# VectorE program of the first group: placement of the gate and bias splits, the w1 low part and the later tiles' row statistics

A Trainium2 kernel in raw Bass, reviewed for correctness before it was run.

## The reference

~~~python
import numpy as np
import jax
import jax.numpy as jnp
def _softmax(x, axis=-1):
    return jax.nn.softmax(x, axis=axis)
def _gelu(x):
    return jax.nn.gelu(x, approximate=True)
def _silu(x):
    return jax.nn.silu(x)
def _sigmoid(x):
    return jax.nn.sigmoid(x)
def _layernorm(x, axis=-1, eps=1e-05):
    m = jnp.mean(x, axis=axis, keepdims=True)
    v = jnp.var(x, axis=axis, keepdims=True)
    return (x - m) / jnp.sqrt(v + eps)
def _scatter_add(tgt, idx, src, axis=0):
    return tgt.at[idx].add(src)
def _segment_sum(src, seg, n):
    return jax.ops.segment_sum(src, seg, n)
kernel_name = 'mk_xattn_ffn_d1_seqx_r8_8c0a59'
def setup_inputs(seed: int=0):
    np.random.seed(seed)
    _w = jnp.asarray
    def _rec_inputs():
        import jax
        import jax.numpy as jnp
        _rk = jax.random.key(seed)
        x = 2.818e-05 + 1 * jax.random.normal(jax.random.fold_in(_rk, 1), (32, 64, 128), jnp.float32)
        _lenS = 64 - jax.random.randint(jax.random.fold_in(_rk, 7), (32,), 0, max(1, 64 // 4) + 1, jnp.int32)
        _lenS2 = 64 - jax.random.randint(jax.random.fold_in(_rk, 8), (32,), 0, max(1, 64 // 4) + 1, jnp.int32)
        _ctx_1024P = jax.random.normal(jax.random.fold_in(_rk, 11), (32, 16, 128), jnp.float32)
        _ctx_1024c = jax.random.dirichlet(jax.random.fold_in(_rk, 511), 0.3 * jnp.ones((16,), jnp.float32), (32, 64))
        _ctx_1024t = jnp.einsum('bsk,bkd->bsd', _ctx_1024c, _ctx_1024P)
        _ctx_1024t = _ctx_1024t * jax.lax.rsqrt(jnp.mean(jnp.square(_ctx_1024t)) + 1e-12) * 0.953939
        ctx_1024 = -0.000392918 + 0.999932 * (_ctx_1024t + 0.3 * jax.random.normal(jax.random.fold_in(_rk, 611), (32, 64, 128), jnp.float32))
        return (x, ctx_1024)
    x, ctx_1024 = _rec_inputs()
    def _L0_xattn_setup():
        import jax, jax.numpy as jnp
        import numpy as np
        B, L, D = (8, 256, 128)
        key = jax.random.key(seed)
        k1, k2, k3 = jax.random.split(key, 3)
        enc_outputs = jax.random.normal(k1, (B, L, D), dtype=jnp.float32)
        x = jax.random.normal(k2, (B, L, D), dtype=jnp.float32)
        Wq = jax.random.normal(k3, (D, D), dtype=jnp.float32) * (1.0 / np.sqrt(D))
        return {'enc_outputs': enc_outputs, 'x': x, 'Wq': Wq}
    _L0_xattn_all = _L0_xattn_setup()
    _L0_xattn_in = {k: v for k, v in _L0_xattn_all.items() if k in ('Wq',)}
    del _L0_xattn_all
    def _L0_ffn_setup():
        import jax, jax.numpy as jnp
        import numpy as np
        TOP_K = 2
        N_EXPERTS = 8
        key = jax.random.key(seed)
        k_x, k_g, k_w1, k_w2 = jax.random.split(key, 4)
        B, S, d_in, d_hid, d_out, E = (8, 256, 128, 256, 128, N_EXPERTS)
        s_gate = float(np.sqrt(6.0 / (d_in + E)))
        s_w1 = float(np.sqrt(6.0 / (d_in + d_hid)))
        s_w2 = float(np.sqrt(6.0 / (d_hid + d_out)))
        x = jax.random.normal(k_x, (B, S, d_in), dtype=jnp.float32)
        gate_W = jax.random.uniform(k_g, (d_in, E), jnp.float32, -s_gate, s_gate)
        W1 = jax.random.uniform(k_w1, (E, d_in, d_hid), jnp.float32, -s_w1, s_w1)
        b1 = jnp.zeros((E, d_hid), jnp.float32)
        W2 = jax.random.uniform(k_w2, (E, d_hid, d_out), jnp.float32, -s_w2, s_w2)
        b2 = jnp.zeros((E, d_out), jnp.float32)
        return {'x': x, 'gate_W': gate_W, 'W1': W1, 'b1': b1, 'W2': W2, 'b2': b2}
    _L0_ffn_all = _L0_ffn_setup()
    _L0_ffn_in = {k: v for k, v in _L0_ffn_all.items() if k in ('gate_W', 'W1', 'b1', 'W2', 'b2')}
    del _L0_ffn_all
    return {'x': x, 'ctx_1024': ctx_1024, 'L0_xattn_Wq': _L0_xattn_in['Wq'], 'L0_ffn_gate_W': _L0_ffn_in['gate_W'], 'L0_ffn_W1': _L0_ffn_in['W1'], 'L0_ffn_b1': _L0_ffn_in['b1'], 'L0_ffn_W2': _L0_ffn_in['W2'], 'L0_ffn_b2': _L0_ffn_in['b2']}
def reference(x, ctx_1024, L0_xattn_Wq, L0_ffn_gate_W, L0_ffn_W1, L0_ffn_b1, L0_ffn_W2, L0_ffn_b2):
    import jax
    import jax.numpy as jnp
    def _L0_xattn_ref(enc_outputs, x, Wq):
        import jax, jax.numpy as jnp
        import numpy as np
        B, L, D = (8, 256, 128)
        d_k = x.shape[-1]
        q = jnp.einsum('bld,hd->blh', x, Wq)
        k = jnp.einsum('bld,hd->blh', enc_outputs, Wq)
        v = k
        scores = jnp.einsum('bqh,bkh->bqk', q, k) / jnp.sqrt(jnp.float32(d_k))
        Lq, Lk = (scores.shape[1], scores.shape[2])
        causal = jnp.tril(jnp.ones((Lq, Lk), dtype=bool))
        scores = jnp.where(causal, scores, -jnp.inf)
        attn = jax.nn.softmax(scores, axis=-1)
        return jnp.einsum('bqk,bkh->bqh', attn, v)
    def _L0_ffn_ref(x, gate_W, W1, b1, W2, b2):
        import jax, jax.numpy as jnp
        import numpy as np
        TOP_K = 2
        N_EXPERTS = 8
        E = W1.shape[0]
        d_in = x.shape[-1]
        d_out = W2.shape[-1]
        x_flat = x.reshape(-1, d_in)
        logits = x_flat @ gate_W
        gates = jax.nn.softmax(logits, axis=-1)
        tk_g, tk_i = jax.lax.top_k(gates, TOP_K)
        tk_g = tk_g / (jnp.sum(tk_g, axis=-1, keepdims=True) + 1e-08)
        cw = jnp.sum(jax.nn.one_hot(tk_i, E, dtype=x.dtype) * tk_g[..., None], axis=1)
        out = x_flat
        for e in range(E):
            h = jax.nn.relu(x_flat @ W1[e] + b1[e])
            out = out + cw[:, e:e + 1] * (h @ W2[e] + b2[e])
        return out.reshape(x.shape[:-1] + (d_out,))
    x = x + _L0_xattn_ref(ctx_1024, _layernorm(x, axis=-1), L0_xattn_Wq)
    x = x + _L0_ffn_ref(_layernorm(x, axis=-1), L0_ffn_gate_W, L0_ffn_W1, L0_ffn_b1, L0_ffn_W2, L0_ffn_b2)
    return x
_drawn_inputs = setup_inputs
def setup_inputs(seed=0):
    import zlib
    import numpy as np
    out = dict(_drawn_inputs(seed))
    spreads = {'L0_ffn_b1': (0.0, 0.296), 'L0_ffn_b2': (0.0, 0.1)}
    factors = {}
    for name, (base, spread) in spreads.items():
        noise = np.random.default_rng([zlib.crc32(name.encode()), seed]).standard_normal(out[name].shape)
        drawn = base * np.exp(spread * noise) if base else spread * noise
        out[name] = jnp.asarray(drawn.astype(out[name].dtype))
    for name, factor in factors.items():
        out[name] = (out[name] * factor).astype(out[name].dtype)
    return out
~~~

## The kernel before

This version passed the check below.

Parts that the change does not touch are left out, as marked.

~~~python
import concourse.bass as bass
from concourse import mybir
from contextlib import ExitStack
fp32 = mybir.dt.float32
fp16 = mybir.dt.float16
i32 = mybir.dt.int32
ALU = mybir.AluOpType
ACT = mybir.ActivationFunctionType
AX = mybir.AxisListType
class Chain:
    def __init__(self, engine, semaphore, base=0):
        self.engine, self.semaphore, self.base, self.count = engine, semaphore, base, 0
    def mark(self, instruction):
        instruction.then_inc(self.semaphore, 1)
        self.count += 1
    def wait(self):
        self.engine.wait_ge(self.semaphore, self.base + self.count)
    def link(self, instruction, meanwhile=None):
        self.mark(instruction)
        if meanwhile:
            meanwhile()
        self.wait()
def xattn_moe(nc, x, ctx, wq, gate_w, w1, b1, w2, b2, out):
    P = 128
    BATCH, SEQ, D = x.shape
    E, _, HID = w1.shape
    TOKENS = BATCH * SEQ
    TILES = TOKENS // P
    TG = 4
    GROUPS = TILES // TG
    GT = TG * P
    C = HID // P
    EPS = 1e-5
    SCALE = float(D) ** -0.5
    MASKED = 1e30
    SX, SW, SH = 16.0, 64.0, 16.0
    FULL = (0, 3, 6)
    FULL_LAST = (0, 7)
    HB = 2 * C
    Y_FREE = 2
    PAIRS = E // 2
# ... lines 42 to 52 left out
    with stack:
        def sb(name, shape, dt=fp32):
            return stack.enter_context(nc.sbuf_tensor(name, shape, dt))
        def bank(name):
            return stack.enter_context(nc.psum_tensor(name, [P, 512], fp32))
        def sem(name):
            return stack.enter_context(nc.semaphore(name))
# ... lines 60 to 63 left out
        b1_rows = sb("b1_rows", [E * C, P])
        b2_rows = sb("b2_rows", [NB2, D])
        w1_sb = sb("w1_sb", [P, E, HID])
        w2_sb = sb("w2_sb", [P, E, C, D])
# ... lines 68 to 78 left out
        w2_lo = sb("w2_lo", [P, E, C, D], fp16)
        gate_hi = sb("gate_hi", [P, E], fp16)
        gate_lo = sb("gate_lo", [P, E], fp16)
        b2_cat = sb("b2_cat", [NB2, D], fp16)
        stats = sb("stats", [P, TILES, 6])
        mv = sb("mv", [P, TILES, 2])
# ... lines 85 to 117 left out
        weight_catT = sb("weight_catT", [NB2, TG, P], fp16)
        x_hi = sb("x_hi", [P, GROUPS, GT], fp16)
        x_lo = sb("x_lo", [P, GROUPS, GT], fp16)
        h = sb("h", [P, HB, GT])
        h_hi = sb("h_hi", [P, HB, GT], fp16)
# ... lines 123 to 127 left out
        LOOP_BANKS = {"xnT": psA, "ctxT": psB, "gT": psC, "scores": psA, "probsT": psB, "uT": psC, "attn": psA,
                      "xfT": psB}
        own = [(psH[0], psH[1]), (psC, psD), (psA, psB), (psY[0], psY[1])]
        HEAD_BANKS = [{"xnT": i, "ctxT": j, "gT": j, "scores": i, "probsT": j, "uT": i, "attn": j, "xfT": i}
                      for i, j in own]
        LAST_BANKS = (psY[1], psA, psB, psC)
        ALL = range(TG)
        def n_is_last(g, e):
            return isinstance(g, int) and g * E + e == GROUPS * E - 1
        wq_in, small_in = sem("wq_in"), sem("small_in")
        x_in, ctx_in = [sem("x_in0"), sem("x_in_rest")], sem("ctx_in")
        w1_in = [sem(f"w1_in{p}") for p in range(PAIRS)]
        w2_in = [sem(f"w2_in{p}") for p in range(PAIRS)]
        out_done = sem("out_done")
        const_zero, const_ready = sem("const_zero"), sem("const_ready")
        prep_ps, gram_ready, wqT_ready = sem("prep_ps"), sem("gram_ready"), sem("wqT_ready")
        b1_ready, small_hi, small_lo = sem("b1_ready"), sem("small_hi"), sem("small_lo")
        w1hi_ready, w1lo_ready = sem("w1hi_ready"), sem("w1lo_ready")
        w2hi_ready, w2lo_ready = sem("w2hi_ready"), sem("w2lo_ready")
# ... lines 147 to 164 left out
        XN_T, GRAM, SCORES, MAX, EXPS, PROBS_T, CONTEXT, VALUES = 1, 2, 3, 3, 3, 5, 6, 7
        RESIDUAL, NORM2, XF_T, X_LO, LOGITS, GATE_TOP = 7, 8, 11, 11, 14, 14
        def head(stages, order=ALL):
            for wave in range(max(stages) + TG):
                for t in order:
# ... lines 170 to 178 left out
        def _(sp):
            sp.dma_start(x_sb[:, 0:TG, :], x_v[:, 0:TG, :]).then_inc(x_in[0], 16)
            sp.dma_start(ctx_sb[:, :, :], ctx_v[:, 0:TG, :]).then_inc(ctx_in, 16)
            def weights(p):
                e = slice(2 * p, 2 * p + 2)
                sp.dma_start(w1_sb[:, e, :], w1_v[:, e, :]).then_inc(w1_in[p], 16)
                sp.dma_start(w2_sb[:, e, :, :].rearrange("p e c n -> p (e c) n"),
                             w2_v[:, 2 * p * C:(2 * p + 2) * C, :]).then_inc(w2_in[p], 16)
            weights(0)
            sp.dma_start(x_sb[:, TG:, :], x_v[:, TG:, :]).then_inc(x_in[1], 16)
            sp.dma_start(gate_sb[:, :], gate_w).then_inc(small_in, 16)
            sp.dma_start(b1_rows[:, :], b1.rearrange("e (c p) -> (e c) p", p=P)).then_inc(small_in, 16)
            for q in range(3):
                sp.dma_start(b2_rows[32 * q:32 * q + E, :], b2).then_inc(small_in, 16)
            for p in range(1, PAIRS):
                weights(p)
# ... lines 195 to 200 left out
            next_context(1)
            for g in range(0, GROUPS - 2):
                next_context(g + 2)
                store(g)
            store(GROUPS - 2)
            for t in range(0, TG, 2):
                i = (GROUPS - 1) * TG + t
                sp.wait_ge(y_used, Y_FREE + GROUPS * E - 1 + t + 2)
                sp.dma_start(out_v[:, i:i + 2, :], acc[:, i:i + 2, :]).then_inc(out_done, 16)
            sp.wait_ge(out_done, 16 * (GROUPS - 1 + TG // 2))
        @block.tensor
        def _(pe):
            def transposes(bank, src, ts, ready, wait=lambda t: None):
                for t in ts:
                    wait(t)
                    nc.tensor.transpose(tiles(bank)[:, t, :], src[:, t, :], ident[:, :]).then_inc(ready, 1)
            def xn_transposes(a, ts, banks):
                transposes(banks["xnT"], xn, ts, xnT_ps, lambda t: pe.wait_ge(xn_ready, a * TG + t + 1))
            def ctx_transposes(a, ts, banks):
                transposes(banks["ctxT"], ctx_sb, ts, ctxT_ps)
            def gram_product(a, ts, banks):
                pe.wait_ge(xnT_ready, a * TG + ts[-1] + 1)
                cols = slice(ts[0] * P, (ts[-1] + 1) * P)
                nc.tensor.matmul(banks["gT"][:, cols], gram[:, :], xnT[:, ts[0]:ts[-1] + 1, :], start=True,
                                 stop=True).then_inc(gT_ps, len(ts))
# ... lines 226 to 231 left out
            def probs_transposes(a, ts, banks):
                transposes(banks["probsT"], probs, ts, probsT_ps, lambda t: pe.wait_ge(probs_ready, a * TG + t + 1))
            def context_product(a, ts, banks):
                pe.wait_ge(probsT_ready, a * TG + ts[-1] + 1)
# ... lines 236 to 243 left out
            def xf_transposes(a, ts, banks):
                transposes(banks["xfT"], xf, ts, xfT_ps, lambda t: pe.wait_ge(xf_ready, a * TG + t + 1))
            def logit_product(a):
                pe.wait_ge(xlo_ready, (a + 1) * TG)
                for t in range(TG):
                    o = psC[:, t * E:(t + 1) * E]
                    hi, lo = (v[:, a, t * P:(t + 1) * P] for v in (x_hi, x_lo))
                    nc.tensor.matmul(o, hi, gate_hi[:, :], start=True, stop=False)
                    nc.tensor.matmul(o, hi, gate_lo[:, :], start=False, stop=False)
                    last = nc.tensor.matmul(o, lo, gate_hi[:, :], start=False, stop=True)
                last.then_inc(logits_ps, 1)
            cat_ps = psD[0:NB2, 0:TG * P // 2].bitcast(fp16).rearrange("p (t n) -> p t n", n=P)
            def cat_transposes(g):
                pe.wait_ge(cat_ready, g + 1)
                for t in range(TG):
                    last = nc.tensor.transpose(cat_ps[:, t, :], weight_cat[:, t, :], ident16[:, :])
                last.then_inc(catT_ps, 1)
            def b2_product(g):
                pe.wait_ge(catT_ready, g + 1)
                for t in range(TG):
                    last = nc.tensor.matmul(tiles(psD)[:, t, :], weight_catT[:, t, :], b2_cat[:, :],
                                            start=True, stop=True)
                last.then_inc(b2_ps, 1)
            def hidden_product(g, e):
                u = (g * E + e) * C
# ... lines 269 to 271 left out
                for c in range(C):
                    pe.wait_ge(h_ready, u + c - 1)
                    w = slice(c * P, (c + 1) * P)
                    nc.tensor.matmul(psH[c][:, :], w1_hi[:, e, w], x_hi[:, g, :], start=True, stop=False)
                    nc.tensor.matmul(psH[c][:, :], w1_hi[:, e, w], x_lo[:, g, :], start=False, stop=False)
                    nc.tensor.matmul(psH[c][:, :], w1_lo[:, e, w], x_hi[:, g, :], start=False,
                                     stop=True).then_inc(z_ps, 1)
            def output_product(g, e):
# ... lines 280 to 290 left out
                for t in range(TG):
                    o = LAST_BANKS[t][:, 0:D] if last_expert else tiles(psY[i])[:, t, :]
                    tok = slice(t * P, (t + 1) * P)
                    for c in range(C):
                        first, final = c == 0, c == C - 1
                        if is_split(g, e):
                            nc.tensor.matmul(o, h_hi[:, C * i + c, tok], w2_hi[:, e, c, :], start=first, stop=False)
                            nc.tensor.matmul(o, h_hi[:, C * i + c, tok], w2_lo[:, e, c, :], start=False, stop=False)
                            last = nc.tensor.matmul(o, h_lo[:, C * i + c, tok], w2_hi[:, e, c, :], start=False, stop=final)
                        else:
                            last = nc.tensor.matmul(o, h[:, C * i + c, tok], w2_sb[:, e, c, :], start=first,
                                                    stop=final)
                    if last_expert:
                        last.then_inc(y_ps, 1)
                if not last_expert:
                    last.then_inc(y_ps, 1)
            def group(g, attention):
                a, banks = g + 1, LOOP_BANKS
# ... lines 309 to 311 left out
                def gram_step():
                    pe.wait_ge(below_ready, a)
                    gram_product(a, ALL, banks)
                steps = [(CAT_T, lambda: cat_transposes(g)), (B2_PRODUCT, lambda: b2_product(g))]
                if attention:
                    steps += [(XN_T, lambda: xn_transposes(a, ALL, banks)), (XN_T, ctx_step),
                              (GRAM, gram_step),
                              (SCORES, lambda: score_product(a, ALL, banks)),
                              (PROBS_T, lambda: probs_transposes(a, ALL, banks)),
                              (CONTEXT, lambda: context_product(a, ALL, banks)), (VALUES, lambda: value_product(a, ALL, banks)),
                              (XF_T, lambda: xf_transposes(a, ALL, banks)), (LOGITS, lambda: logit_product(a))]
                for e in range(E):
                    if e < E - 1:
# ... lines 325 to 329 left out
                    run(steps, 2 * e + 1)
            pe.wait_ge(const_ready, 1)
            pe.wait_ge(wq_in, 16)
            nc.tensor.matmul(psY[1][:, 0:D], wq_sb[:, :], wq_sb[:, :], start=True, stop=True)
# ... lines 334 to 344 left out
            def stage(product):
                return lambda t: product(0, [t], HEAD_BANKS[t])
            head({0: both_transposes, 1: first_gram, 2: stage(score_product), 3: stage(probs_transposes),
                  4: stage(context_product), 5: stage(value_product), 9: stage(xf_transposes)})
            pe.wait_ge(x1_ready, 2)
            pe.wait_ge(small_in, 16 * 5)
            nc.tensor.transpose(psD[:, 0:E * C], b1_rows[:, :], ident[0:E * C, 0:E * C]).then_inc(prep_ps, 1)
            pe.wait_ge(w1lo_ready, 1)
            for t in range(TG):
                pe.wait_ge(xlo_ready, t + 1)
                tok = slice(t * P, (t + 1) * P)
                for c in range(C):
                    w = slice(c * P, (c + 1) * P)
                    nc.tensor.matmul(psH[c][:, tok], w1_hi[:, 0, w], x_hi[:, 0, tok], start=True, stop=False)
                    nc.tensor.matmul(psH[c][:, tok], w1_hi[:, 0, w], x_lo[:, 0, tok], start=False, stop=False)
                    last = nc.tensor.matmul(psH[c][:, tok], w1_lo[:, 0, w], x_hi[:, 0, tok], start=False, stop=True)
                    if t == TG - 1:
                        last.then_inc(z_ps, 1)
            pe.wait_ge(small_lo, 1)
            logit_product(0)
            for g in range(0, GROUPS - 1):
                group(g, True)
            group(GROUPS - 1, False)
        @block.scalar
        def _(act):
            def copy(dst, src, ready, scale=1.0):
                nc.scalar.activation(dst, src, ACT.Copy, scale=scale).then_inc(ready, 1)
            def evacuate(dst, bank, ps, ready, scale=1.0):
                def step(a, ts, banks):
                    act.wait_ge(ps, a * TG + ts[-1] + 1)
                    v = slice(ts[0], ts[-1] + 1)
                    nc.scalar.activation(dst[:, v, :], tiles(banks[bank])[:, v, :], ACT.Copy,
                                         scale=scale).then_inc(ready, len(ts))
# ... lines 378 to 388 left out
            def x_hi_part(a, ts, banks):
                act.wait_ge(xfT_ps, a * TG + ts[-1] + 1)
                cols = slice(ts[0] * P, (ts[-1] + 1) * P)
                nc.scalar.activation(x_hi[:, a, cols], banks["xfT"][:, cols], ACT.Copy,
                                     scale=SX).then_inc(xhi_ready, len(ts))
# ... lines 394 to 400 left out
            def hidden_relu(g, e):
                n = g * E + e
                for c in range(C):
                    act.wait_ge(z_ps, n * C + c + 1)
                    scale = SH / (SX * SW) if is_split(g, e) else 1.0
                    bias = b1T[:, int(is_split(g, e)), e * C + c:e * C + c + 1]
                    if is_split(g, e):
# ... lines 408 to 410 left out
            def group(g, attention):
                a = g + 1
                steps = [(CAT_T, lambda: cat_out(g))]
                banks = LOOP_BANKS
                if attention:
                    steps += [(XN_T, lambda: xn_out(a, ALL, banks)), (XN_T, lambda: ctx_out(a, ALL, banks)),
                              (GRAM, lambda: gram_out(a, ALL, banks)), (EXPS, lambda: softmax(a, ALL, banks)),
                              (PROBS_T, lambda: probs_out(a, ALL, banks)),
                              (CONTEXT, lambda: context_out(a, ALL, banks)),
                              (XF_T, lambda: x_hi_part(a, ALL, banks)), (GATE_TOP, lambda: gate_exps(a))]
                for e in range(E):
                    if e < E - 1:
# ... lines 423 to 428 left out
            def w1_hi_part(p):
                act.wait_ge(w1_in[p], 16)
                copy(w1_hi[:, 2 * p:2 * p + 2, :], w1_sb[:, 2 * p:2 * p + 2, :], w1hi_ready, scale=SW)
            def w2_hi_part(p):
                act.wait_ge(w2_in[p], 16)
                copy(w2_hi[:, 2 * p:2 * p + 2, :, :], w2_sb[:, 2 * p:2 * p + 2, :, :], w2hi_ready, scale=SW)
            act.wait_ge(prep_ps, 1)
            copy(gram[:, :], psY[1][:, 0:D], gram_ready, scale=-SCALE)
# ... lines 437 to 440 left out
            def stage(step):
                return lambda t: step(0, [t], HEAD_BANKS[t])
            def second_weights(t):
                if t == 0:
                    w1_hi_part(1)
                    w2_hi_part(1)
            head({0: both_out, 1: stage(gram_out), 2: stage(softmax), 3: stage(probs_out),
                  4: stage(context_out), 8: second_weights, 9: stage(x_hi_part)})
            act.wait_ge(prep_ps, 2)
            nc.scalar.activation(b1T[:, 0, :], psD[:, 0:E * C], ACT.Copy, scale=SX * SW)
            copy(b1T[:, 1, :], psD[:, 0:E * C], b1_ready, scale=SH)
            act.wait_ge(b1_ready, 1)
# ... lines 453 to 457 left out
            w2_hi_part(3)
            for g in range(0, GROUPS - 1):
                group(g, True)
            group(GROUPS - 1, False)
        @block.gpsimd
        def _(pool):
# ... lines 464 to 467 left out
            nc.gpsimd.affine_select(out=ident[:, :], in_=ident[:, :], compare_op=ALU.not_equal, fill=1.0, base=0,
                                    pattern=[[-1, P]], channel_multiplier=1).then_inc(const_ready, 1)
            nc.gpsimd.affine_select(out=ident16[:, :], in_=ident16[:, :], compare_op=ALU.not_equal, fill=1.0,
                                    base=0, pattern=[[-1, P]], channel_multiplier=1).then_inc(const_zero, 1)
# ... lines 472 to 478 left out
            nc.gpsimd.memset(restart[:, :, 0:1], 0.0)
            nc.gpsimd.memset(half[:, :], -0.5).then_inc(const_ready, 1)
            nc.gpsimd.memset(weight_cat[:, :, :], 0.0).then_inc(const_ready, 1)
            nc.gpsimd.memset(b2_cat[:, :], 0.0).then_inc(const_ready, 1)
            pool.wait_ge(const_ready, 4)
            def attention_rstd(a, ts):
                v = slice(ts[0], ts[-1] + 1)
                pool.wait_ge(var2_ready, a * TG + ts[-1] + 1)
                nc.gpsimd.tensor_tensor(rstd2[:, v], var2[:, v], half[:, v], ALU.pow).then_inc(rstd2_ready, len(ts))
# ... lines 488 to 490 left out
            def first_norm(a):
                mean, inv = (over(v, D) for v in (mv[:, bass.ts(a, TG), 0], rstd[:, bass.ts(a, TG)]))
                first_rstd(a * TG, TG)
                nc.gpsimd.tensor_tensor(xn[:, :, :], x_sb[:, bass.ts(a, TG), :], mean, ALU.subtract).then_inc(centred, 1)
                pool.wait_ge(centred, a)
                pool.wait_ge(rstd_ready, (a + 1) * TG)
                nc.gpsimd.tensor_tensor(xn[:, :, :], xn[:, :, :], inv, ALU.mult).then_inc(xn_ready, TG)
            def base_sum(a):
                pool.wait_ge(xf_ready, (a + 1) * TG)
                nc.gpsimd.tensor_tensor(acc[:, bass.ts(a, TG), :], x1[:, :, :], xf[:, :, :],
                                        ALU.add).then_inc(base_ready, 1)
            def hidden_lo0(g, e):
                if is_split(g, e):
                    i = C * (e % 2)
                    pool.wait_ge(h_ready, (g * E + e) * C + 1)
                    nc.gpsimd.tensor_tensor(h_lo[:, i, :], h[:, i, :], h_hi[:, i, :],
                                            ALU.subtract).then_inc(hlo0_ready, 1)
            def group(g, attention):
                a = g + 1
                steps = [(NORM2, lambda: attention_rstd(a, ALL)), (XF_T, lambda: base_sum(a))] if attention else []
                if attention:
                    first_norm(a)
# ... lines 513 to 522 left out
            pool.wait_ge(w1_in[0], 16)
            nc.gpsimd.tensor_scalar(w1_hi[:, 0:2, :], w1_sb[:, 0:2, :], SW, None, ALU.mult).then_inc(w1hi_ready, 1)
            pool.wait_ge(w2_in[0], 16)
            nc.gpsimd.tensor_scalar(w2_hi[:, 0:2, :, :], w2_sb[:, 0:2, :, :], SW, None,
                                    ALU.mult).then_inc(w2hi_ready, 1)
            for t in range(TG):
                attention_rstd(0, [t])
            base_sum(0)
            hidden_lo0(0, 0)
            pool.wait_ge(var_ready, TILES)
            for g in range(0, GROUPS - 1):
                group(g, True)
            group(GROUPS - 1, False)
        @block.vector
        def _(dve):
            def row_stats(t):
                return nc.vector.bn_stats(stats[:, t, :], x_sb[:, t, :])
            def mean_and_var(t0, t1, chain):
                for t in range(t0, t1):
                    last = nc.vector.bn_aggr(mv[:, t, :], stats[:, t, :])
                chain.link(last)
                nc.vector.tensor_scalar(mv[:, t0:t1, 1], mv[:, t0:t1, 1], EPS, None, ALU.add).then_inc(var_ready, t1 - t0)
            def first_norm(t):
                dve.wait_ge(rstd_ready, t + 1)
                nc.vector.tensor_scalar(xn[:, t, :], x_sb[:, t, :], mv[:, t, 0:1], rstd[:, t:t + 1],
                                        ALU.subtract, ALU.mult).then_inc(xn_ready, 1)
            def mask_and_max(a, ts, banks):
                dve.wait_ge(scores_ps, a * TG + ts[-1] + 1)
                for t in ts:
                    nc.vector.tensor_tensor_reduce(
                        out=neg_s[:, t, :], in0=tiles(banks["scores"])[:, t, :], in1=mask[:, :], scale=1.0,
                        scalar=3e38, op0=ALU.add, op1=ALU.min,
                        accum_out=neg_max[:, t:t + 1]).then_inc(neg_ready, 1)
            def invert_sums(a, ts, chain):
                v = slice(ts[0], ts[-1] + 1)
                dve.wait_ge(probs_ready, a * TG + ts[-1] + 1)
                chain.mark(nc.vector.reciprocal(inv_sum[:, v], row_sum[:, v]))
            def residual_and_norm(a, ts, banks, chain):
                v = slice(ts[0], ts[-1] + 1)
                chain.wait()
                dve.wait_ge(attn_ps, a * TG + ts[-1] + 1)
                for t in ts:
                    last = nc.vector.scalar_tensor_tensor(
                        out=x1[:, t, :], in0=tiles(banks["attn"])[:, t, :], scalar=inv_sum[:, t:t + 1],
                        in1=x_sb[:, a * TG + t, :], op0=ALU.mult, op1=ALU.add)
                last.then_inc(x1_ready, len(ts))
                dve.wait_ge(x1_ready, a * TG + ts[-1] + 1)
                for t in ts:
                    last = nc.vector.bn_stats(stats2[:, t, :], x1[:, t, :])
                chain.link(last)
                for t in ts:
                    last = nc.vector.bn_aggr(mv2[:, t, :], stats2[:, t, :])
                chain.link(last)
                nc.vector.tensor_scalar(var2[:, v], mv2[:, v, 1], EPS, None, ALU.add).then_inc(var2_ready, len(ts))
            def second_norm(a, ts):
                for t in ts:
                    dve.wait_ge(rstd2_ready, a * TG + t + 1)
                    nc.vector.tensor_scalar(xf[:, t, :], x1[:, t, :], mv2[:, t, 0:1], rstd2[:, t:t + 1],
                                            ALU.subtract, ALU.mult).then_inc(xf_ready, 1)
            def x_lo_part(a, ts, banks):
                dve.wait_ge(xhi_ready, a * TG + ts[-1] + 1)
                cols = slice(ts[0] * P, (ts[-1] + 1) * P)
                nc.vector.scalar_tensor_tensor(out=x_lo[:, a, cols], in0=banks["xfT"][:, cols], scalar=SX,
                                               in1=x_hi[:, a, cols], op0=ALU.mult,
                                               op1=ALU.subtract).then_inc(xlo_ready, len(ts))
            first, second = top8[:, :, 0], top8[:, :, 1]
            TT = nc.vector.tensor_tensor
            def gate_top(a, chain):
                dve.wait_ge(logits_ps, a + 1)
                chain.link(nc.vector.tensor_scalar(logits[:, :, :], psC[:, 0:TG * E].rearrange("p (t e) -> p t e", e=E),
                                                   1.0 / (SX * SW), None, ALU.mult))
                for t in range(TG):
                    last = nc.vector.max(top8[:, t, :], logits[:, t, :])
                chain.link(last)
                TT(below[:, :, :], logits[:, :, :], over(first, E), ALU.subtract).then_inc(below_ready, 1)
                TT(is_second[:, :, :], logits[:, :, :], over(second, E), ALU.is_equal)
                TT(one_above[:, :], first, second, ALU.is_gt)
                chain.link(TT(above[:, :, :], logits[:, :, :], over(second, E), ALU.is_gt))
            def gate_choice(a, chain, meanwhile):
                between = meanwhile or [None] * 4
                chain.link(nc.vector.tensor_tensor_scan(
                    nth[:, :, :].rearrange("p t e -> p (t e)"), restart[:, :, :].rearrange("p t e -> p (t e)"),
                    is_second[:, :, :].rearrange("p t e -> p (t e)"), 0.0, ALU.mult, ALU.add), between[0])
                chain.link(TT(nth[:, :, :], nth[:, :, :], over(one_above[:, :], E), ALU.add), between[1])
                chain.link(nc.vector.scalar_tensor_tensor(out=chosen[:, :, :], in0=nth[:, :, :], scalar=2.0,
                                                          in1=is_second[:, :, :], op0=ALU.is_le, op1=ALU.mult),
                           between[2])
                chain.link(TT(chosen[:, :, :], chosen[:, :, :], above[:, :, :], ALU.add), between[3])
            def gate_weights(a, chain):
                dve.wait_ge(gate_exp_ready, a + 1)
                chain.link(TT(chosen[:, :, :], chosen[:, :, :], gate_exp[:, :, :], ALU.mult))
                nc.vector.reduce_sum(sum_two[:, :], chosen[:, :, :], axis=AX.X)
                chain.link(nc.vector.reduce_sum(sum_all[:, :], gate_exp[:, :, :], axis=AX.X))
                chain.link(nc.vector.scalar_tensor_tensor(out=sum_two[:, :], in0=sum_all[:, :], scalar=1e-8,
                                                          in1=sum_two[:, :], op0=ALU.mult, op1=ALU.add))
                chain.link(nc.vector.reciprocal(inv_two[:, :], sum_two[:, :]))
                chain.link(TT(weight[:, :, :], chosen[:, :, :], over(inv_two[:, :], E), ALU.mult))
                dve.wait_ge(y_used, Y_FREE + a * E)
                nc.vector.tensor_scalar(weight_y[:, :, :], weight[:, :, :], 1.0 / (SH * SW), None, ALU.mult)
                nc.vector.tensor_scalar(weight_cat[:, :, 64:64 + E], weight[:, :, :], SX, None, ALU.mult)
                chain.link(nc.vector.tensor_scalar(weight_cat[:, :, 0:E], weight[:, :, :], SX, None, ALU.mult))
                nc.vector.scalar_tensor_tensor(out=weight_cat[:, :, 32:32 + E], in0=weight[:, :, :], scalar=SX,
                                               in1=weight_cat[:, :, 0:E], op0=ALU.mult,
                                               op1=ALU.subtract).then_inc(cat_ready, 1)
                dve.wait_ge(cat_ready, a + 1)
            def hidden_lo(g, e):
                if is_split(g, e):
                    i = C * (e % 2) + 1
                    dve.wait_ge(h_ready, (g * E + e + 1) * C)
                    nc.vector.tensor_tensor(h_lo[:, i, :], h[:, i, :], h_hi[:, i, :],
                                            ALU.subtract).then_inc(hlo_ready, 1)
            def add_expert(g, e):
                n = g * E + e
# ... lines 636 to 640 left out
                for t in range(TG):
                    o = acc[:, g * TG + t, :]
                    y = tiles(psY[e % 2])[:, t, :]
                    if n_is_last(g, e):
                        dve.wait_ge(y_ps, n + t + 1)
                        y = LAST_BANKS[t][:, 0:D]
                    last = nc.vector.scalar_tensor_tensor(out=o, in0=y, scalar=weight_y[:, t, e:e + 1], in1=o,
                                                          op0=ALU.mult, op1=ALU.add)
                    if n_is_last(g, e):
                        last.then_inc(y_used, 1)
                if not n_is_last(g, e):
                    last.then_inc(y_used, 1)
            def add_b2(g):
                dve.wait_ge(b2_ps, g + 1)
                dve.wait_ge(y_used, Y_FREE + g * E + 3)
                o = acc[:, bass.ts(g, TG), :]
                nc.vector.scalar_tensor_tensor(out=o, in0=tiles(psD), scalar=1.0 / (SX * SW), in1=o,
                                               op0=ALU.mult, op1=ALU.add).then_inc(b2_added, 1)
                dve.wait_ge(b2_added, g + 1)
            LINKS = 2 + 14
            def group(g, attention, chain):
                a = g + 1
                steps = [(B2_ADD, lambda: add_b2(g))]
                if attention:
                    banks = LOOP_BANKS
                    steps += [(MAX, lambda: mask_and_max(a, ALL, banks)),
                              (RESIDUAL, lambda: invert_sums(a, ALL, chain)), (RESIDUAL, lambda: residual_and_norm(a, ALL, banks, chain)),
                              (NORM2, lambda: second_norm(a, ALL)), (X_LO, lambda: x_lo_part(a, ALL, banks)),
                              (GATE_TOP, lambda: gate_top(a, chain))]
                gate_choice(g, chain, [lambda: hidden_lo(g, 1), None, None, None])
                gate_weights(g, chain)
                for e in range(E):
                    if 0 < e < E - 1:
                        hidden_lo(g, e + 1)
                    elif e and attention:
                        hidden_lo(g + 1, 0)
                    run(steps, 2 * e)
                    add_expert(g, e)
                    run(steps, 2 * e + 1)
            dve.sem_inc(y_used, Y_FREE)
            chain = Chain(dve, dve_chain)
            dve.wait_ge(x_in[0], 16)
            for t in range(TG):
                chain.link(row_stats(t))
                mean_and_var(t, t + 1, chain)
            for t in range(TG):
                first_norm(t)
            def first_residual(t):
                residual_and_norm(0, [t], HEAD_BANKS[t], chain)
            dve.wait_ge(small_in, 16 * 5)
            dve.wait_ge(const_ready, 4)
            nc.vector.tensor_scalar(gate_hi[:, :], gate_sb[:, :], SW, None, ALU.mult)
            rows = [slice(32 * q, 32 * q + E) for q in range(3)]
            for r in rows:
                last = nc.vector.tensor_scalar(b2_cat[r, :], b2_rows[r, :], SW, None, ALU.mult)
            last.then_inc(small_hi, 1)
            dve.wait_ge(small_hi, 1)
            nc.vector.scalar_tensor_tensor(out=gate_lo[:, :], in0=gate_sb[:, :], scalar=SW, in1=gate_hi[:, :],
                                           op0=ALU.mult, op1=ALU.subtract)
            nc.vector.scalar_tensor_tensor(out=b2_cat[rows[2], :], in0=b2_rows[rows[2], :], scalar=SW,
                                           in1=b2_cat[rows[2], :], op0=ALU.mult,
                                           op1=ALU.subtract).then_inc(small_lo, 1)
            def w1_lo_part(p):
                dve.wait_ge(w1hi_ready, p + 1)
                w = (slice(None), slice(2 * p, 2 * p + 2), slice(None))
                nc.vector.scalar_tensor_tensor(out=w1_lo[w], in0=w1_sb[w], scalar=SW, in1=w1_hi[w],
                                               op0=ALU.mult, op1=ALU.subtract).then_inc(w1lo_ready, 1)
            def w2_lo_part(p):
                dve.wait_ge(w2hi_ready, p + 1)
                w = (slice(None), slice(2 * p, 2 * p + 2), slice(None), slice(None))
                nc.vector.scalar_tensor_tensor(out=w2_lo[w], in0=w2_sb[w], scalar=SW, in1=w2_hi[w],
                                               op0=ALU.mult, op1=ALU.subtract).then_inc(w2lo_ready, 1)
            def more_stats(t):
                if t == 0:
                    dve.wait_ge(x_in[1], 16)
                for i in range(GROUPS - 1):
                    row_stats(TG + (GROUPS - 1) * t + i)
            def first_parts(t):
                invert_sums(0, [t], chain)
                if t == 0:
                    w1_lo_part(0)
            def first_max(t):
                mask_and_max(0, [t], HEAD_BANKS[t])
                if t < TG - 1:
                    more_stats(t + 1)
            more_stats(0)
            head({2: first_max, 4: first_parts, 5: first_residual,
                  7: lambda t: second_norm(0, [t]), 10: lambda t: x_lo_part(0, [t], HEAD_BANKS[t])}, order=ALL[::-1])
            w2_lo_part(0)
            w1_lo_part(1)
            w2_lo_part(1)
            mean_and_var(TG, TILES, chain)
            hidden_lo(0, 0)
            gate_top(0, chain)
            for p in range(2, PAIRS):
                w1_lo_part(p)
                w2_lo_part(p)
            LINKS_BEFORE = chain.count
            for g in range(0, GROUPS - 1):
                inner = Chain(dve, dve_chain, LINKS_BEFORE + g * LINKS)
                group(g, True, inner)
                assert inner.count == LINKS, inner.count
            group(GROUPS - 1, False, Chain(dve, dve_chain, LINKS_BEFORE + (GROUPS - 1) * LINKS))
_INS = ['x', 'ctx_1024', 'L0_xattn_Wq', 'L0_ffn_gate_W', 'L0_ffn_W1', 'L0_ffn_b1', 'L0_ffn_W2', 'L0_ffn_b2']
_OUTS = [((32, 64, 128), 'float32')]
def kernel(**inputs):
    import numpy as _np
    import concourse.bacc as _bacc
    from concourse import mybir as _mybir
    from concourse.bass_utils import run_bass_kernel_spmd as _run
    nc = _bacc.Bacc("TRN2", target_bir_lowering=False, num_devices=1)
    arrays, args = {}, []
    for name in _INS:
        a = _np.ascontiguousarray(inputs[name])
        arrays[f"in_{name}_dram"] = a
        args.append(nc.dram_tensor(f"in_{name}_dram", a.shape, _mybir.dt.from_np(a.dtype), kind="ExternalInput").ap())
    for i, (shape, dtype) in enumerate(_OUTS):
        dt = _mybir.dt.from_np(_np.dtype(dtype))
        args.append(nc.dram_tensor(f"out_{i}_dram", shape, dt, kind="ExternalOutput").ap())
    xattn_moe(nc, *args)
    r = _run(nc, [arrays], core_ids=[0])
    return r.results[0]["out_0_dram"]
~~~

## The change

The change gets the first group's attention through VectorE sooner. The gate and b2 splits, which wait for five small DMAs, leave the front of the queue and run in `small_parts` after the first score maximum. The low part of the first W1 pair and the row statistics of tiles 4 to 12 are spread over the later `first_max` slots. The last three tiles' statistics run after the head, just before their means and variances are needed.

~~~diff
--- before.py
+++ after.py
@@ -686,21 +686,8 @@
             for t in range(TG):
                 first_norm(t)
             def first_residual(t):
                 residual_and_norm(0, [t], HEAD_BANKS[t], chain)
-            dve.wait_ge(small_in, 16 * 5)
-            dve.wait_ge(const_ready, 4)
-            nc.vector.tensor_scalar(gate_hi[:, :], gate_sb[:, :], SW, None, ALU.mult)
-            rows = [slice(32 * q, 32 * q + E) for q in range(3)]
-            for r in rows:
-                last = nc.vector.tensor_scalar(b2_cat[r, :], b2_rows[r, :], SW, None, ALU.mult)
-            last.then_inc(small_hi, 1)
-            dve.wait_ge(small_hi, 1)
-            nc.vector.scalar_tensor_tensor(out=gate_lo[:, :], in0=gate_sb[:, :], scalar=SW, in1=gate_hi[:, :],
-                                           op0=ALU.mult, op1=ALU.subtract)
-            nc.vector.scalar_tensor_tensor(out=b2_cat[rows[2], :], in0=b2_rows[rows[2], :], scalar=SW,
-                                           in1=b2_cat[rows[2], :], op0=ALU.mult,
-                                           op1=ALU.subtract).then_inc(small_lo, 1)
             def w1_lo_part(p):
                 dve.wait_ge(w1hi_ready, p + 1)
                 w = (slice(None), slice(2 * p, 2 * p + 2), slice(None))
                 nc.vector.scalar_tensor_tensor(out=w1_lo[w], in0=w1_sb[w], scalar=SW, in1=w1_hi[w],
@@ -709,27 +696,37 @@
                 dve.wait_ge(w2hi_ready, p + 1)
                 w = (slice(None), slice(2 * p, 2 * p + 2), slice(None), slice(None))
                 nc.vector.scalar_tensor_tensor(out=w2_lo[w], in0=w2_sb[w], scalar=SW, in1=w2_hi[w],
                                                op0=ALU.mult, op1=ALU.subtract).then_inc(w2lo_ready, 1)
-            def more_stats(t):
-                if t == 0:
-                    dve.wait_ge(x_in[1], 16)
+            def small_parts():
+                dve.wait_ge(small_in, 16 * 5)
+                dve.wait_ge(const_ready, 4)
+                nc.vector.tensor_scalar(gate_hi[:, :], gate_sb[:, :], SW, None, ALU.mult)
+                rows = [slice(32 * q, 32 * q + E) for q in range(3)]
+                for r in rows:
+                    last = nc.vector.tensor_scalar(b2_cat[r, :], b2_rows[r, :], SW, None, ALU.mult)
+                last.then_inc(small_hi, 1)
+                dve.wait_ge(small_hi, 1)
+                nc.vector.scalar_tensor_tensor(out=gate_lo[:, :], in0=gate_sb[:, :], scalar=SW, in1=gate_hi[:, :],
+                                               op0=ALU.mult, op1=ALU.subtract)
+                nc.vector.scalar_tensor_tensor(out=b2_cat[rows[2], :], in0=b2_rows[rows[2], :], scalar=SW,
+                                               in1=b2_cat[rows[2], :], op0=ALU.mult,
+                                               op1=ALU.subtract).then_inc(small_lo, 1)
+            def more_stats(n):
+                dve.wait_ge(x_in[1], 16)
                 for i in range(GROUPS - 1):
-                    row_stats(TG + (GROUPS - 1) * t + i)
-            def first_parts(t):
-                invert_sums(0, [t], chain)
-                if t == 0:
-                    w1_lo_part(0)
+                    row_stats(TG + (GROUPS - 1) * n + i)
             def first_max(t):
                 mask_and_max(0, [t], HEAD_BANKS[t])
-                if t < TG - 1:
-                    more_stats(t + 1)
-            more_stats(0)
-            head({2: first_max, 4: first_parts, 5: first_residual,
+                for part in ([small_parts], [lambda: more_stats(0), lambda: more_stats(1)],
+                             [lambda: w1_lo_part(0), lambda: more_stats(2)], [])[t]:
+                    part()
+            head({2: first_max, 4: lambda t: invert_sums(0, [t], chain), 5: first_residual,
                   7: lambda t: second_norm(0, [t]), 10: lambda t: x_lo_part(0, [t], HEAD_BANKS[t])}, order=ALL[::-1])
             w2_lo_part(0)
             w1_lo_part(1)
             w2_lo_part(1)
+            more_stats(3)
             mean_and_var(TG, TILES, chain)
             hidden_lo(0, 0)
             gate_top(0, chain)
             for p in range(2, PAIRS):
~~~

## The check

The check is the build for the chip, then a run in the instruction-level simulator with its race detector on. The run must end, and the outputs must be finite and agree with the reference within bounds. The ways it can end:

A. it passes
B. a data race: two accesses to the same memory (SBUF, PSUM or DRAM) that nothing orders, a PSUM bank conflict among them
C. a semaphore race: a wait that different increments can meet, or an increment or clear that is not ordered with a wait and can change what the wait sees
D. deadlock or hang: instructions wait on each other for ever, whether the build finds the cycle, the simulator stops, or the run times out
E. NaN or inf turns up in an output or on the way
F. wrong values: finite, but they differ from the reference by more than the check allows
G. a read of memory that was never written or still holds another tile's data, or an access out of bounds
H. the build refuses the kernel: no space, an operand or instruction that the hardware rules do not allow, or a check of the builder such as low-precision accumulation
I. the chip stops the program with an error

## The review, before the run

Sizes: TOKENS = 2048, TILES = 16, TG = 4, GROUPS = 4. `more_stats(n)` therefore writes `stats` for tiles 4+3n to 6+3n. Calls 0, 1, 2 and 3 cover 4 to 15 exactly once, so nothing is left unwritten.

**Stats into bn_aggr (least trusted).** `row_stats` issues `bn_stats` with no increment. Its reader is `bn_aggr(mv[:, t, :], stats[:, t, :])` in `mean_and_var(TG, TILES, chain)`.
- Before, the last `more_stats` call sat in `first_max(2)`. Many completion waits followed it on VectorE, such as the `chain.link(last)` pairs in `residual_and_norm`. A wait on a later VectorE instruction also covers the earlier `bn_stats`.
- Now `more_stats(3)` stands directly before `mean_and_var`. The queue reads: wait `x_in[1]`, `bn_stats` 13, 14, 15, `bn_aggr` 4 … 15, and only then `chain.link(last)`.
- The `x_in[1]` wait precedes the writes and concerns a DMA. Nothing between the write of `stats[:, 13:16, :]` and its reads waits on VectorE.
- Tiles 4 to 12 are safe, since `first_residual` waits follow their statistics.

The Trainium skill's VectorE page says that the drain does not make a same-engine read-after-write safe, and that a semaphore wait or one intervening VectorE op removed the stale reads measured. Eleven instructions lie between each write and its read here, so the values would probably be right. A detector that orders by semaphores still sees an unordered pair.

The kernel's own style points the same way. The opening loop writes `chain.link(row_stats(t))` before the same `bn_aggr`. `invert_sums` marks its result, and `residual_and_norm` still calls `chain.wait()` despite other work in between.

**Mask.** The old `dve.wait_ge(const_ready, 4)` preceded every `mask_and_max`; now the first one runs before it. An order remains. GpSimd passes `pool.wait_ge(const_ready, 4)` before its rstd work, and VectorE's `first_norm` waits on `rstd_ready` before the head. The mask's own lines are not shown, but they lie ahead of that GpSimd wait.

**small_parts.** The gate, b1 and three b2 loads give 5 × 16 = 80, matching `small_in`. These DMAs come before any SP wait that is shown. The `b2_cat` memset is covered by `const_ready` = 4. The `small_hi` wait still separates the high parts from the low parts. PE waits for `small_lo` before `logit_product(0)`, and `b2_product` comes later in PE order.

**w1hi_ready.** GpSimd increments for pair 0 and ScalarE for pair 1, so `wait_ge(w1hi_ready, 1)` must not be met by ScalarE. VectorE now waits in `first_max(2)`, wave 4. `first_max(3)` is in wave 5, and ScalarE needs its `neg_ready` for softmax before `second_weights` in wave 8. The ScalarE increment still follows the wait.

**Deadlock.** GpSimd's `w1_hi` for pair 0 needs its DMA and the early rstd work, whose `var_ready` increments VectorE has already issued. PE needs `w1lo_ready` only after the head. No cycle was found.

**Chain counts.** `more_stats` adds no marks. `LINKS_BEFORE` is read from the count, and the per-group assertion is untouched.

**Banks and b1.** PE still waits `x1_ready` ≥ 2 before it reuses psD. Shapes, dtypes and arithmetic are unchanged, so numerics are the same and there are no new build rules to meet.

One suspicion stays open: no wait separates the last three statistics from their aggregation.

A 11%, B 83%, C 2%, D 1%, E 0.5%, F 1%, G 1%, H 0.3%, I 0.2%

Forecast: B

## The result

The version failed with a data race.

~~~text
RaceCondition: Single-core race (core 0)
READ(stats) without proper synchronization with prior op WRITE(stats) which is DVE instruction #72, but this READ is only synchronized with DVE instructions through #64.
Prior Instruction I-1988 : DVE BNStats wait:S[x_in_rest]>=16 out=[dt.float32@stats_set+78:[[96, 128], [1, 6]]] in=[dt.float32@x_sb_set+1664:[[2048, 128], [1, 128]]] 
Current Instruction I-2000 : DVE BNStatsAggregate out=[dt.float32@mv_set+26:[[32, 128], [1, 2]]] in=[dt.float32@stats_set+78:[[96, 128], [1, 6]]] 
~~~

## The repair

A later version passed the same check. Against the failing version:

~~~diff
--- before.py
+++ after.py
@@ -708,30 +708,32 @@
                 dve.wait_ge(small_hi, 1)
                 nc.vector.scalar_tensor_tensor(out=gate_lo[:, :], in0=gate_sb[:, :], scalar=SW, in1=gate_hi[:, :],
                                                op0=ALU.mult, op1=ALU.subtract)
                 nc.vector.scalar_tensor_tensor(out=b2_cat[rows[2], :], in0=b2_rows[rows[2], :], scalar=SW,
                                                in1=b2_cat[rows[2], :], op0=ALU.mult,
                                                op1=ALU.subtract).then_inc(small_lo, 1)
             def more_stats(n):
                 dve.wait_ge(x_in[1], 16)
                 for i in range(GROUPS - 1):
-                    row_stats(TG + (GROUPS - 1) * n + i)
+                    last = row_stats(TG + (GROUPS - 1) * n + i)
+                return last
             def first_max(t):
                 mask_and_max(0, [t], HEAD_BANKS[t])
                 for part in ([small_parts], [lambda: more_stats(0), lambda: more_stats(1)],
                              [lambda: w1_lo_part(0), lambda: more_stats(2)], [])[t]:
                     part()
             head({2: first_max, 4: lambda t: invert_sums(0, [t], chain), 5: first_residual,
                   7: lambda t: second_norm(0, [t]), 10: lambda t: x_lo_part(0, [t], HEAD_BANKS[t])}, order=ALL[::-1])
+            chain.mark(more_stats(3))
             w2_lo_part(0)
             w1_lo_part(1)
             w2_lo_part(1)
-            more_stats(3)
+            chain.wait()
             mean_and_var(TG, TILES, chain)
             hidden_lo(0, 0)
             gate_top(0, chain)
             for p in range(2, PAIRS):
                 w1_lo_part(p)
                 w2_lo_part(p)
             LINKS_BEFORE = chain.count
             for g in range(0, GROUPS - 1):
                 inner = Chain(dve, dve_chain, LINKS_BEFORE + g * LINKS)
~~~

## Which parts matter

Each of these was run through the same check:

- only the part of the repair at lines 717 to 717 (from `row_stats(TG + (GROUPS - 1) * n + i)`) of the failing version: failed with a data race, as before
- only the part of the repair at lines 728 to 728 (from `more_stats(3)`) of the failing version: read memory that it had not written, or went out of bounds ("RuntimeError: Attempt to read data for sbuf tensor stats (id: 29) accessed memory that's uninitialized")
- the repair without its part at lines 725 to 725 (from `w2_lo_part(0)`) of the failing version: read memory that it had not written, or went out of bounds ("RuntimeError: Attempt to read data for sbuf tensor stats (id: 29) accessed memory that's uninitialized")
- the repair without its part at lines 728 to 728 (from `more_stats(3)`) of the failing version: failed with a data race ("RaceCondition: Single-core race (core 0) / WRITE(stats) without proper synchronization with prior op WRITE(stats) which is DVE instruction #69, but this WRITE is only synchronized with DVE instructions through #64. / Prior Instruction I-1982 : DVE BNStats wait:S[x_in_rest]>=16 out=[dt.float32@stats_set+78:[[96, 128], [1, 6]]] in=[dt.float32@x_sb_set+1664:[[2048, 128], [1, 128]]] ")

## Why

**The lines.** After the change, `more_stats(3)` stands directly before `mean_and_var(TG, TILES, chain)`. Its three `bn_stats` write `stats` for tiles 13, 14 and 15 and increment no semaphore. The `bn_aggr` instructions that read those rows run before the `chain.link(last)` inside `mean_and_var`. No wait stands between those writes and reads. `dve.wait_ge(x_in[1], 16)`, attached to the first `bn_stats`, comes before the writes and concerns the input load, not VectorE.

**Reading the message.** `stats` holds 6 values per tile, so `stats_set+78` is tile 13. `x_sb_set+1664` is 13 × 128 and `mv_set+26` is 13 × 2, the same tile. From I-1988 (the write for tile 13), two more `bn_stats` and the nine `bn_aggr` of tiles 4 to 12 are eleven instructions, so the `bn_aggr` of tile 13 is I-2000. The report is thus the first read of a row from the moved call. The aggregations of tiles 4 to 12 drew no complaint, because their statistics lie before VectorE waits in the head.

**Why "through #64".** The write is #72. In front of it stand `w2_lo_part(0)`, `w1_lo_part(1)` and `w2_lo_part(1)` (three instructions), and before those the four `x_lo_part` instructions. That makes #65 to #71 and leaves #64 as the last `second_norm` instruction. This fits the waits: `x_lo_part` waits on `xhi_ready`, whose increment depends, through ScalarE and the PE transpose, on `xf_ready` from `second_norm`. Part of `head` is left out, so this reading is arithmetic that fits, not something the tool states.

**Why the version before passed.** There `more_stats(3)` was called from `first_max(2)`. The later `first_residual` calls contain `chain.link` waits on later VectorE instructions, and those covered the earlier `bn_stats`. The old placement was ordered by instructions that have nothing to do with `stats`.

**The repair.** `last = row_stats(...)` and `return last` hand out the third `bn_stats`. `chain.mark(more_stats(3))` puts an increment on it, and `chain.wait()` before `mean_and_var` waits for it. One mark on the third instruction was accepted for all three rows. This is a real wait between writer and reader, so it cures the ordering and does not merely silence the checker. `LINKS_BEFORE` is read from `chain.count` and absorbs the extra mark.

**What the partial runs decide.**
- Returning `last` alone changes nothing: the same race. It is only plumbing for the mark.
- With only the late `more_stats(3)` replaced by `chain.wait()`, or with the repair lacking the early marked call, tiles 13 to 15 are never written, and `stats` is reported uninitialised.
- Without the replacement of the late call, `more_stats(3)` runs twice, and the second write of tile 13 races with the first (the first is #69, and the second is synchronized only through #64). The three `w2_lo_part`/`w1_lo_part` calls between them therefore supply no ordering to the checker.

**Not settled.** No run has the marked call early and the wait removed with no second call. No run keeps the call late and adds a wait, for example `chain.link(more_stats(3))` in place together with the returned `last`. By the same reasoning that should pass (not run). Moving the call ahead of the three low-part steps would then be a matter of overlapping the wait with other work, not of correctness.

## On a chip

Harm is unlikely but not excluded. The Trainium skill's VectorE page says that consecutive VectorE instructions without a semaphore can read stale data, and that one intervening VectorE op removed the stale reads measured; here eleven instructions lie between each write and its read. No run on a chip is shown, and that page's measurements name neither `bn_stats` nor `bn_aggr`.

## The review in hindsight

The review forecast B and named the place. The deciding step was writing out the new queue order: "wait `x_in[1]`, `bn_stats` 13, 14, 15, `bn_aggr` 4 … 15, and only then `chain.link(last)`". It saw that the one wait present belongs to a DMA, and it asked what had ordered the pair in the version before: the waits inside `residual_and_norm`.

It also separated tiles 4 to 12, which later waits cover, from tiles 13 to 15. The report bears that out by naming tile 13 first. Its count of eleven instructions between write and read agrees with I-1988 and I-2000. Comparing with the opening loop's `chain.link(row_stats(t))` gave independent support. No real flaw shows.

## What to carry to other kernels

When an instruction without its own increment is moved later in a queue, find which wait used to cover it and check whether that wait still lies between it and its reader. Program order on VectorE does not order a write and a read for the race detector, even with other instructions in between. A wait on the semaphore of a DMA that does not depend on the writer does not help: the wait must depend, directly or through other engines, on the completion of the writer or of a later VectorE instruction. If the call is moved earlier to hide the wait, put the mark on the last writer and the wait before the first reader.
